# A change to a kernel

A Trainium2 kernel in raw Bass. Each change is traced through the code before it is run; then its result is given, and at the end why.

## The inputs

From the reference program:

~~~python
kernel_name = 'mk_macaron_d1_jaxref_r8_6294f9'
~~~

The reference program's inputs, by name, type and shape:

~~~text
L0_attn_u: float32 [2, 1024, 512]
L0_attn_Lambda_ri: float32 [64, 2]
L0_attn_p_ri: float32 [64, 2]
L0_attn_q_ri: float32 [64, 2]
L0_attn_Vc_ri: float32 [64, 64, 2]
L0_attn_Ct_ri: float32 [1, 64, 2]
L0_attn_Bp: float32 [64, 1]
L0_attn_D: float32 [1]
L0_attn_log_step: float32 [1]
L0_ffn_gate_q: int32 [1376, 512]
L0_ffn_gate_scale: float32 [1376]
L0_ffn_gate_A: float32 [512, 32]
L0_ffn_gate_B: float32 [32, 1376]
L0_ffn_up_q: int32 [1376, 512]
L0_ffn_up_scale: float32 [1376]
L0_ffn_up_A: float32 [512, 32]
L0_ffn_up_B: float32 [32, 1376]
L0_ffn_down_q: int32 [512, 1376]
L0_ffn_down_scale: float32 [512]
L0_ffn_down_A: float32 [1376, 32]
L0_ffn_down_B: float32 [32, 512]
~~~

## The kernel

This version passes the check below. Parts that the changes do not touch are left out, as marked.

~~~python
from contextlib import ExitStack
import concourse.bass as bass
from concourse import mybir
ALU = mybir.AluOpType
ACT = mybir.ActivationFunctionType
F32, F16, I32 = mybir.dt.float32, mybir.dt.float16, mybir.dt.int32
P = 128
Q_ZERO, Q_STEP, LR_SCALE, EPS = 7.5, 0.005, 0.02, 1e-5
Z_SCALE = 2.0 ** 9
A_SCALE = B_SCALE = 2.0 ** 8
P_SCALE = 2.0 ** 4
# ... lines 12 to 17 stand in the diff
    I = gq_d.shape[1]
    R = b_d.shape[0] // 4
    NS = state_d.shape[0]
    KH = H // P
    M = -(-I // P)
    LAST = I - (M - 1) * P
    SUBS = T // P
    TILES = T // 512
    N2 = 2 * TILES
    TS = 4
    L = H
    HH = H // 2
    HALF = HH + 2 * R
# ... lines 31 to 34 left out
    FAST = 2
    CONV_IN = 2
    T3, B22, B11, B21, T1, T4, T2 = range(7)
# ... lines 38 to 44 left out
    with ExitStack() as ctx:
        def sb(name, shape, dt=F32):
            return ctx.enter_context(nc.sbuf_tensor(name, shape, dt))
        def sem(name):
            return ctx.enter_context(nc.semaphore(name))
        pair = [ctx.enter_context(nc.psum_tensor(f"banks{2 * i}_{2 * i + 1}", [P, 2, 512], F32)) for i in range(4)]
        bank = [pair[i // 2][:, i % 2, :] for i in range(8)]
# ... lines 52 to 58 left out
        X = sb("X", [P, SUBS, H])
# ... lines 60 to 62 left out
        a_w = sb("a_w", [P, KH, 4 * R], F16)
        gb_w = sb("gb_w", [P, I], F16)
        ub_w = sb("ub_w", [P, I], F16)
        db_w = sb("db_w", [P, H], F16)
        scales = sb("scales", [P, 2, M])
        d_scale = sb("d_scale", [P, H])
        xT_all = sb("xT", [P, 14 * HH])
# ... lines 70 to 72 left out
        work = sb("work", [P, 4096])
        ring = sb("ring", [P, 7552])
        PT = sb("PT", [P, 2, 512], F16)
# ... lines 76 to 92 left out
        lam, pv, lv, bp = (state[:, 0:2], state[:, 2:4], state[:, 4:8].rearrange("n (i c) -> n i c", i=2),
                           state[0:NS, 8:9])
        vct = sb("vct", [NS, 2, P])
# ... lines 96 to 99 left out
        rr = sb("rr", [P, 2, 2])
# ... lines 101 to 113 left out
        def view(flat, start, n, *free, dt=F32):
            size = 1
            for d in free:
                size *= d
            words = size if dt != F16 else size // 2
            piece = flat[0:n, start:start + words]
            if dt != F32:
                piece = piece.bitcast(dt)
            if len(free) > 1:
                dims = "abcd"[:len(free)]
                piece = piece.rearrange(f"p ({' '.join(dims)}) -> p {' '.join(dims)}",
                                        **dict(zip(dims[1:], free[1:])))
            return piece
        xT = view(xT_all, 0, P, 2, 14, HH, dt=F16)
        zs = view(zs_all, 0, P, 7, HH)
        z16 = view(z16_all, 0, P, 2, 2, 7, HH, dt=F16)
        xT_plain = view(xT_all, 0, P, 2, KH, 512, dt=F16)
        zs_plain = view(zs_all, 0, P, 2, H)
        z16_plain = view(z16_all, 0, P, TS, 2, H, dt=F16)
        hT = view(hT_all, 0, P, M, 2, 512, dt=F16)
        t_up = [view(work, 1024 * s, P, 2, HH) for s in range(2)]
        t_gate = [view(work, 1024 * s + 512, P, 2, HH) for s in range(2)]
# ... lines 136 to 142 stand in the diff
        gq_raw = view(ring, 0, P, KH, I, dt=I32)
        up_raw = [view(hT_all, m0 * 512, P, KH, min(m1 * P, I) - m0 * P, dt=I32) for m0, m1 in CHUNKS]
        DQ = 7
        dq_early = [view(ring, KH * I, P, 4, H, dt=I32), view(xT_all, 2048, P, DQ - 4, H, dt=I32)]
        dq_late = view(ring, 0, P, M - DQ, H, dt=I32)
        def dq_raw(m):
            return dq_early[0][:, m, :] if m < 4 else dq_early[1][:, m - 4, :] if m < DQ else dq_late[:, m - DQ, :]
        omega = view(ring, 2048, P, 3, L // 2)
# ... lines 151 to 156 stand in the diff
            ring[:, 3072:3072 + TS * H].bitcast(F16).rearrange("p (j a k t) -> p j a k t", j=TS, a=2, k=KH)
        toep16, dsum = view(ring, 5760, P, 2, L, dt=F16), view(ring, 6656, P, H)
        s_x = [sem(f"x_sub{j}_loaded") for j in range(TS)]
        s_xrest = [sem(f"x_rest_part{c}_loaded") for c in range(2)]
        s_q = [sem(f"gate_up_chunk{c}_loaded") for c in range(len(CHUNKS))]
        s_dq = [sem(f"down_part{c}_loaded") for c in range(2)]
# ... lines 163 to 169 stand in the diff
        s_tab = sem("tables_loaded")
        s_released = sem("transpose_released")
# ... lines 172 to 178 left out
        s_scales = sem("scales_ready")
        s_ahi = sem("low_rank_a_hi_ready")
        s_aw = sem("low_rank_a_ready")
        s_bhi = [sem(f"low_rank_b_{g}_hi_ready") for g in ("gate", "up")]
        s_bw = sem("low_rank_b_ready")
# ... lines 184 to 189 left out
        s_bmm = sem("s4_b_mm")
        s_bread = sem("s4_b_copied")
# ... lines 192 to 203 left out
        class Ffn:
            def __init__(self):
                def s(what):
                    return sem(f"ffn_{what}")
# ... lines 208 to 211 left out
                self.z_d, self.z_t = s("z_differences"), s("z_sums")
                self.zq_hi, self.zq_lo = s("z_quarters_hi"), s("z_quarters_lo")
# ... lines 214 to 219 stand in the diff
                self.pd_mm, self.pd_hi, self.pd_stack = s("pd_mm"), s("pd_hi"), s("pd_stack")
                self.pd_t, self.pd_out = s("pd_transposed"), s("PdT_ready")
# ... lines 222 to 241 left out
        def after(eng, semaphore, count):
            if count > 0:
                eng.wait_ge(semaphore, count)
        def p_bank(n, i):
            return bank[4 + i % 3] if n == 0 else bank[1] if n <= FAST else bank[2]
# ... lines 247 to 250 left out
        def _(sp):
            for j in range(TS):
                sp.dma_start(X[:, j, :], x_v[:, j, :]).then_inc(s_x[j], 16)
            gq_v = gq_d.rearrange("(k p) i -> p k i", p=P)
            uq_v = uq_d.rearrange("(k p) i -> p k i", p=P)
            for c, (m0, m1) in enumerate(CHUNKS):
# ... lines 257 to 265 stand in the diff
            sp.dma_start(d_scale[:, :], ds_d.partition_broadcast(P)).then_inc(s_lrd, 16)
            for part, (m0, m1) in zip(dq_early, ((0, 4), (4, DQ))):
                sp.dma_start(part, dq_d[m0 * P:m1 * P, :].rearrange("(m p) h -> p m h", p=P)).then_inc(s_dq[0], 16)
            for half in range(2):
                at = slice(half * NS, (half + 1) * NS)
                sp.dma_start(state[at, :], state_d[:, 0:9]).then_inc(s_kin, 16)
                sp.dma_start(vct[:, :, at], state_d[:, 9:].rearrange("n (c m) -> n c m", c=2)).then_inc(s_kin, 16)
            sp.dma_start(opk[:, :, 0:2], opk_d[:, :, 0:2]).then_inc(s_kin, 16)
            sp.dma_start(opk[1:P, :, 2:4], opk_d[1:P, :, 0:2]).then_inc(s_kin, 16)
# ... lines 275 to 280 stand in the diff
                         dq_d[DQ * P:(M - 1) * P, :].rearrange("(m p) h -> p m h", p=P)).then_inc(s_dq[1], 16)
            sp.dma_start(dq_late[0:LAST, M - 1 - DQ, :], dq_d[(M - 1) * P:I, :]).then_inc(s_dq[1], 16)
            for half in range(2):
                sp.dma_start(omega[half * NS:(half + 1) * NS, :, half:],
                             omega_d[:, half:L // 2].partition_broadcast(NS)).then_inc(s_omega, 16)
            sp.dma_start(omega[NS:P, :, 0:1], omega_d[:, L // 2:L // 2 + 1].partition_broadcast(NS),
                         allow_slow_non_contiguous=True).then_inc(s_omega, 16)
            def p_transpose(n, i):
                cols = slice(sub(n, i) * P, sub(n, i) * P + P)
                sp.wait_ge(f.p_stack, n * TS + i + 1)
                if n <= FAST:
                    sp.wait_ge(f.ul_mm, n * M)
                else:
                    sp.wait_ge(f.lr_up, block(n, 0))
                sp.sem_inc(s_released, 1)
                sp.dma_start(PT[:, :, cols], p_stack[:, i % 2, :, :, :].rearrange("p g a r -> p (g a r)"),
                             transpose=True).then_inc(f.PT[i % 2], 16)
            def x_transposes(n):
                for j in range(TS):
                    sp.wait_ge(f.z16, n * TS + j + 1)
                    sp.sem_inc(s_released, 1)
                    sp.dma_start(xT_plain[:, :, :, j * P:(j + 1) * P].rearrange("p a k t -> p (a k) t"),
                                 z16_plain[:, j, :, :].rearrange("p a h -> p (a h)"), transpose=True)\
                        .then_inc(f.xT[j], 16)
# ... lines 305 to 366 left out
        def _(pool):
# ... lines 368 to 381 left out
            def cast_gate(c):
                cols = slice(CHUNKS[c][0] * P, min(CHUNKS[c][1] * P, I))
                pool.wait_ge(s_q[c], 32)
                pool.tensor_scalar(gw[:, :, cols], gq_raw[:, :, cols], -Q_ZERO, 1.0, ALU.add, ALU.mult)\
                    .then_inc(s_gcast, 1)
# ... lines 387 to 437 left out
            def z_low(n, j, half):
                q, ops = 2 * (n - FAST) + j, (slice(0, 4), slice(4, 7))[half]
                pool.wait_ge(f.zq_hi, 4 * q + 3 + half)
                pool.tensor_tensor(z16[:, j, 1, ops, :], zs[:, ops, :], z16[:, j, 0, ops, :], ALU.subtract)\
                    .then_inc(f.zq_lo, 1)
            ln_rstd(0, 0, 1, 2)
            pool.wait_ge(s_ahi, 2)
# ... lines 445 to 454 stand in the diff
                    ln_rstd(1, 0, 1)
                if m in (0, DQ):
                    pool.wait_ge(s_dq[m // DQ], 32)
                pool.tensor_scalar(dw[0:rows[m], m, 0:H], dq_raw(m)[0:rows[m], :], -Q_ZERO, 1.0,
                                   ALU.add, ALU.mult).then_inc(s_dcast, 1)
# ... lines 460 to 472 left out
            for n in range(FAST, N2):
                more, c = n + 1 < N2, conv_group(n)
# ... lines 475 to 496 left out
        def _(act):
            act.dma_start(step_in[:, :], step_d.partition_broadcast(P)).then_inc(s_step_in, 16)
            act.dma_start(a_raw, a_d.rearrange("(k p) r -> p k r", p=P)).then_inc(s_lr, 16)
            act.dma_start(scales[:, :, :], scales_d).then_inc(s_scale_in, 16)
            act.wait_ge(s_step_in, 16)
# ... lines 502 to 508 stand in the diff
                    act.wait_ge(f.PT[i % 2], (n - 1) * 32 + i // 2 * 16)
# ... lines 510 to 516 stand in the diff
                act.wait_ge(f.p_t0, j + 1)
                nc.scalar.activation(PT[:, :, j * P:(j + 1) * P],
                                     bank[7][:, 0:P].bitcast(F16).rearrange("p (a t) -> p a t", a=2),
                                     ACT.Copy).then_inc(f.PT0, 1)
            def pd_high(n, j):
# ... lines 522 to 524 left out
                for slot, col in ((0, 0), (3, 0), (2, R)):
                    last = nc.scalar.activation(pd_stack[:, j % 2, slot, :], acc(j)[:, 1, HH + col:HH + col + R],
                                                ACT.Copy, scale=1.0 / (H_SCALE * A_SCALE))
                last.then_inc(f.pd_hi, 1)
            def pd_copy(n, j):
                act.wait_ge(f.pd_t, n * TS + j + 1)
                after(act, f.dl_mm, n * TS + j)
                nc.scalar.activation(PdT[:, j * P:(j + 1) * P], aux_banks(n)[0][:, 0:P // 2].bitcast(F16), ACT.Copy)\
                    .then_inc(f.pd_out, 1)
            def x_out(j, k, bank_t):
                act.wait_ge(f.tp0, k + 1)
                nc.scalar.activation(xT_plain[:, :, :, j * P:(j + 1) * P],
                                     bank[bank_t][:, :].bitcast(F16).rearrange("p (a k t) -> p a k t", a=2, k=KH),
                                     ACT.Copy).then_inc(f.xT0[j], 1)
# ... lines 539 to 550 left out
            def sum_silu(n, m):
# ... lines 552 to 554 left out
                nc.scalar.activation(silu[0:r, b, :].rearrange("p (c t) -> p c t", c=2), gate_sums(m), ACT.Silu,
                                     scale=LR_OUT).then_inc(f.silu[b], 1)
            def z_high(n, j, i):
                q, k = 2 * (n - FAST) + j, n * TS + 2 * j + 2
                ops = (slice(1, 3), slice(3, 5), slice(0, 1), slice(5, 7))[i]
# ... lines 560 to 570 left out
                nc.scalar.activation(z16[:, j, 0, ops, :], zs[:, ops, :], ACT.Copy).then_inc(f.zq_hi, 1)
            def conv_norm(i):
                act.wait_ge(c_nb, i // TS + 1)
                after(act, c_z16, i - 1)
                nc.scalar.activation(czs[:, i % 2, :], X[:, i, :], ACT.Identity, bias=c_bias[:, i:i + 1],
                                     scale=c_rstd[:, i:i + 1]).then_inc(c_zs, 1)
            def conv_high(i):
# ... lines 578 to 580 left out
                nc.scalar.activation(cz16[:, q, 0, :], czs[:, i % 2, :], ACT.Copy).then_inc(c_zhi, 1)
            def plain_blocks(n):
                for m in range(M):
# ... lines 584 to 588 left out
                    act.wait_ge(f.u_mm, n * M + m + 1)
# ... lines 590 to 596 stand in the diff
            def fast_blocks(n, c):
                for m in range(M):
                    s, r, k = m % 2, rows[m], block(n, m)
                    sums = bank[4 * s + 3][0:r, 0:HH]
                    act.wait_ge(f.p1, k + 1)
                    after(act, f.up_s, k - 1)
                    if m == 1:
                        act.wait_ge(f.x_out, n * TS)
# ... lines 605 to 608 left out
                    nc.scalar.activation(t_gate[s][0:r, 1, :], bank[4 * s + 1][0:r, 0:HH], ACT.Copy,
                                         scale=scales[0:r, 0, m:m + 1]).then_inc(f.t5, 1)
# ... lines 611 to 624 left out
            def tile(n):
                more, s4, c = n + 1 < N2, n + 1 == FAST, conv_group(n)
# ... lines 627 to 643 left out
                pd_copy(n, 0)
                if more:
                    p_high(n + 1, 0)
# ... lines 647 to 663 stand in the diff
            def low_rank_a_high():
                act.wait_ge(s_lr, 16)
                nc.scalar.activation(a_w[:, :, 0:2 * R], a_raw, ACT.Copy, scale=A_SCALE).then_inc(s_ahi, 1)
                nc.scalar.activation(a_raw, a_raw, ACT.Copy, scale=A_SCALE).then_inc(s_ahi, 1)
            def cast_up(c):
                act.wait_ge(s_q[c], 32)
# ... lines 670 to 692 stand in the diff
        def _(dve):
            V = nc.vector
            def ln_stats(n, *order):
                for i in order:
                    k, s = n * TS + i, (n * TS + sub(n, i)) % SUBS
                    if n >= TILES:
                        dve.wait_ge(c_out, s + 1)
                    V.bn_stats(stats[:, :], X[:, s, :])
                    dve.drain()
                    V.bn_aggr(meanvar[:, i, :], stats[:, :]).then_inc(f.agg, 1)
                    dve.wait_ge(f.agg, k + 1)
                    V.tensor_scalar(veps[:, i, :], meanvar[:, i, 1:2], EPS, 1.0 / Z_SCALE ** 2,
                                    ALU.add, ALU.mult).then_inc(f.var, 1)
            def ln_scale(n, j):
                b, k = j % 2, n * TS + j
                after(dve, f.z16, k - 1)
                dve.wait_ge(f.rstd, k + 1)
                V.tensor_scalar(zs_plain[:, b, :], X[:, k % SUBS, :], meanvar[:, j, 0:1], rstd[:, j, :],
                                ALU.subtract, ALU.mult).then_inc(f.zs, 1)
            def ln_high(n, j):
                dve.wait_ge(f.zs, n * TS + j + 1)
                if n == 1:
                    dve.wait_ge(f.tp0, j + 1)
                V.tensor_copy(z16_plain[:, j, 0, :], zs_plain[:, j % 2, :]).then_inc(f.zhi, 1)
# ... lines 717 to 720 left out
            def ln_apply(n, j):
                ln_scale(n, j)
                ln_high(n, j)
                ln_low(n, j)
            def x_out(j, k, bank_t):
                dve.wait_ge(f.tp0, k + 1)
                V.tensor_copy(xT_plain[:, :, :, j * P:(j + 1) * P],
                              bank[bank_t][:, :].bitcast(F16).rearrange("p (a k t) -> p a k t", a=2, k=KH))\
                    .then_inc(f.xT0[j], 1)
# ... lines 730 to 737 left out
            def z_differences(n, j):
# ... lines 739 to 743 left out
                V.tensor_tensor(zs[:, T4, :], zs[:, T1, :], zs[:, T4, :], ALU.subtract).then_inc(f.z_t, 1)
            def z_sums(n, j):
# ... lines 746 to 748 left out
                V.tensor_tensor(zs[:, T3, :], zs[:, B22, :], zs[:, T3, :], ALU.subtract).then_inc(f.z_t, 1)
            def z_step(n, m):
                if m in (0, 1):
                    ln_stats(n, m)
                elif m in (5, 6):
                    ln_stats(n, m - 3)
                elif m in (2, 8):
                    z_apply(n, m // 8)
                elif m in (3, 9):
# ... lines 758 to 767 stand in the diff
                dve.wait_ge(f.pd_hi, n * TS + j + 1)
                V.scalar_tensor_tensor(pd_stack[:, j % 2, 1, :], acc(j)[:, 1, HH:HH + R],
                                       1.0 / (H_SCALE * A_SCALE), pd_stack[:, j % 2, 0, :],
                                       ALU.mult, ALU.subtract).then_inc(f.pd_stack, 1)
            def h_product(n, m, up):
# ... lines 773 to 783 left out
            def up_scaled(n, m):
# ... lines 785 to 787 left out
                V.scalar_tensor_tensor(up_sums(m), up_sums(m), scales[0:r, 1, m:m + 1], t_up[s][0:r, :, :],
                                       ALU.mult, ALU.add).then_inc(f.up_s, 1)
# ... lines 790 to 801 left out
            def down_add(n, j):
# ... lines 803 to 807 left out
                V.scalar_tensor_tensor(dsum[:, :], aux_banks(n)[1][:, :], 0.5 * LR_SCALE / B_SCALE,
                                       dtmp[:, b, :], ALU.mult, ALU.add).then_inc(f.dsum, 1)
                dve.wait_ge(f.dsum, k + 1)
                V.tensor_tensor(X[:, s, :], X[:, s, :], dsum[:, :], ALU.add).then_inc(f.x_out, 1)
                if n < TILES and j < 3:
                    conv_stats(n, j)
            def conv_stats(n, j):
                s = n * TS + j
                dve.wait_ge(f.x_out, s + 1)
# ... lines 817 to 821 left out
                V.tensor_scalar(c_veps[:, s:s + 1], c_meanvar[:, 1:2], EPS, 1.0 / Z_SCALE ** 2,
                                ALU.add, ALU.mult).then_inc(c_var, 1)
            def plain_blocks(n):
                for m in range(M):
# ... lines 826 to 843 stand in the diff
                        z_step(n + 1, m)
# ... lines 845 to 868 left out
            def tile(n):
                more, s4, c = n + 1 < N2, n + 1 == FAST, conv_group(n)
                (plain_blocks if n < FAST else fast_blocks)(n)
# ... lines 872 to 886 stand in the diff
                down_add(n, 1)
                if n == 0:
                    weight_sum(2, 0, 1)
# ... lines 890 to 894 left out
                down_read(n, 2)
# ... lines 896 to 918 stand in the diff
                last = slice(3 * R, 4 * R)
                V.tensor_scalar(d_scale[:, :], d_scale[:, :], 0.5 * Q_STEP / H_SCALE, None, ALU.mult)
                V.tensor_scalar(db_w[:, :], db_raw, B_SCALE, None, ALU.mult).then_inc(s_dhi, 1)
                dve.wait_ge(s_dhi, 1)
                V.scalar_tensor_tensor(db_w[last, :], db_raw[last, :], B_SCALE, db_w[last, :],
                                       ALU.mult, ALU.subtract)
            def down_a():
                V.tensor_scalar(dw[:, :, H:H + R], da_raw, A_SCALE, None, ALU.mult).then_inc(s_dhi, 1)
                dve.wait_ge(s_dhi, 2)
                V.scalar_tensor_tensor(dw[:, :, H + R:H + 2 * R], da_raw, A_SCALE, dw[:, :, H:H + R],
                                       ALU.mult, ALU.subtract).then_inc(s_dw, 1)
            steps = [0]
            def link(ins):
                steps[0] += 1
                ins.then_inc(s_k, 1)
# ... lines 934 to 940 stand in the diff
                dve.wait_ge(s_vzero, 2)
                link(V.tensor_copy(rr[:, :, 1], pv))
                for i in range(2):
                    lr, li = lv[:, i, 0:1], lv[:, i, 1:2]
                    V.tensor_scalar(vt[:, 0, :], rr[:, 1, :], li, None, ALU.mult)
                    link(V.tensor_scalar(vt[:, 1, :], rr[:, 0, :], li, None, ALU.mult))
                    V.scalar_tensor_tensor(wv[:, 2 * i:2 * i + 2], rr[:, 0, :], lr, vt[:, 0, :],
                                           ALU.mult, ALU.add)
                    link(V.scalar_tensor_tensor(wv[:, 4 + 2 * i:6 + 2 * i], rr[:, 1, :], lr, vt[:, 1, :],
                                                ALU.mult, ALU.subtract))
                for half in range(2):
                    at, c = slice(half * NS, (half + 1) * NS), 8 * half
                    V.tensor_copy(w1[at, c:c + 8], wv[at, :])
                    V.tensor_copy(w2[at, c:c + 4], wv[at, 4:8])
                    V.tensor_scalar(w2[at, c + 4:c + 8], wv[at, 0:4], -1.0, None, ALU.mult).then_inc(s_vectors, 1)
# ... lines 956 to 958 left out
            def weight_sum(i, *halves):
                out, a, b, op = ((S1, GATE1, GATE2, ALU.add), (S3, UP1, GATE1, ALU.subtract),
                                 (S2, S1, UP1, ALU.subtract), (S4, UP2, S2, ALU.subtract))[i]
                for k in halves:
                    if i == 0 and k == 0:
                        dve.wait_ge(s_gcast, len(CHUNKS))
                        dve.wait_ge(s_ucast, len(CHUNKS))
                    after(dve, s_wsum, (0, 0, 2, 6)[i])
                    V.tensor_tensor(w[:, out + k, :], w[:, a + k, :], w[:, b + k, :], op).then_inc(s_wsum, 1)
            def product(o, ar, ai, br, bi):
                V.tensor_tensor(cw[:, 12, :], ar, br, ALU.mult)
                V.tensor_tensor(cw[:, 13, :], ai, bi, ALU.mult)
                V.tensor_tensor(cw[:, 14, :], ar, bi, ALU.mult)
                link(V.tensor_tensor(cw[:, 15, :], ai, br, ALU.mult))
                V.tensor_tensor(cw[:, o, :], cw[:, 12, :], cw[:, 13, :], ALU.subtract)
                link(V.tensor_tensor(cw[:, o + 1, :], cw[:, 14, :], cw[:, 15, :], ALU.add))
# ... lines 975 to 1022 left out
            def conv_add(i):
# ... lines 1024 to 1026 left out
                V.scalar_tensor_tensor(X[:, i, :], c_bank[i % TS][:, :], k_scale[:, 0:1], X[:, i, :],
                                       ALU.mult, ALU.add).then_inc(c_out, 1)
# ... lines 1029 to 1038 left out
            ln_scale(0, 0)
            x_stats(2)
# ... lines 1041 to 1063 stand in the diff
        def _(pe):
            mm = nc.tensor.matmul
            def x_transpose(j, k, bank_t):
# ... lines 1067 to 1070 left out
                for a in range(2):
                    for c in range(KH):
                        last = nc.tensor.transpose(dst[:, a, c, :], z16_plain[:, j, a, c * P:(c + 1) * P],
                                                   ident16[:, :])
                last.then_inc(f.tp0, 1)
            def p_product(n, i):
                s = sub(n, i)
                if n == 0:
                    pe.wait_ge(f.xT0[i], 1)
                elif n < FAST:
                    pe.wait_ge(f.xT[i], n * 16)
                else:
# ... lines 1083 to 1097 stand in the diff
                after(pe, f.PT0, j)
                for g in range(2):
                    last = nc.tensor.transpose(bank[7][:, g * P // 2:(g + 1) * P // 2].bitcast(F16),
                                               p_stack[:, j % 2, g, :, :].rearrange("p a r -> p (a r)"), ident16[:, :])
                last.then_inc(f.p_t0, 1)
            def h_ready(n, m):
                if m == 0:
                    for last in (M - 4, M - 5):
                        pe.wait_ge(f.hlo[last % 2], uses(n, last) + 1)
                if m >= M - 3:
                    pe.wait_ge(f.hlo[m % 2], uses(n, m) + 1)
            def down_pass(n, j, c, blocks):
                width, src = (HALF, HH)[c], (slice(HH, H + 2 * R), slice(0, HH))[c]
# ... lines 1111 to 1116 left out
                for m in blocks:
# ... lines 1118 to 1121 left out
                    for a in range(2):
                        last = mm(acc(j)[:, 1 - c, 0:width], hT[0:rows[m], m, a, j * P:(j + 1) * P],
                                  dw[0:rows[m], m, src], start=(m == 0 and a == 0),
                                  stop=(m == M - 1 and a == 1))
                if blocks[-1] == M - 1:
                    last.then_inc((f.pd_mm, f.d_mm[j % 2])[c], 1)
# ... lines 1128 to 1140 left out
            def low_rank(n, g, m):
                b, r, cols = m % 2, rows[m], slice(m * P, m * P + rows[m])
                if m == 0 and g == 0:
                    if n == 0:
                        pe.wait_ge(f.PT0, TS)
# ... lines 1146 to 1153 stand in the diff
                    pe.wait_ge((f.tg, f.tu)[g][b], uses(n, m) + 1)
                    mm(dst[0:r, :], wb[:, cols], PT[:, g, :], start=False, stop=True,
                       skip_group_check=True).then_inc(done, 1)
                else:
                    sums, ready, done = ((gate_sums(m), f.gate_s, f.lr_gate), (up_sums(m), f.up_s, f.lr_up))[g]
                    pe.wait_ge(ready, block(n, m) + 1)
                    for c in range(2):
                        last = mm(sums[:, c, :], wb[:, cols], PT[:, g, c * HH:(c + 1) * HH], start=False, stop=True,
                                  skip_group_check=True)
                    last.then_inc(done, 1)
            def product(n, g, m):
                b, r, cols = m % 2, rows[m], slice(m * P, m * P + rows[m])
                wg, dst, done = ((gw, gate_bank[b], f.g_mm), (uw, up_bank[b], f.u_mm))[g]
# ... lines 1167 to 1174 stand in the diff
                    pe.wait_ge((s_gcast, s_ucast)[g], 1 + sum(m >= m1 for _, m1 in CHUNKS))
                for c in range(KH):
                    for a in range(2):
                        last = mm(dst[0:r, :], wg[:, c, cols], xT_plain[:, a, c, :],
# ... lines 1179 to 1190 stand in the diff
                    for a in range(2):
                        last = mm(dst[0:r, 0:HH], w[:, blocks + k, cols], xT[:, a, 2 * op + k, :],
                                  start=(first and k == 0 and a == 0), stop=(k == 1 and a == 1),
                                  skip_group_check=True)
                return last
            def fast_blocks(n):
                c = conv_group(n - 1)
                for m in range(M):
                    s, k = m % 2, block(n, m)
                    up_1, up_2, gate_1, gate_2 = bank[4 * s:4 * s + 4]
                    if m == 0:
                        for j in range(2):
                            pe.wait_ge(f.xTq[j], 32 * (n - FAST + 1))
# ... lines 1204 to 1217 left out
                    part(m, up_2, S1, T1, True).then_inc(f.p5, 1)
                    pe.wait_ge(f.t11, k + 1)
                    part(m, gate_2, S2, T2, False).then_inc(f.p6, 1)
# ... lines 1221 to 1229 left out
                    part(m, up_2, S4, B22, False).then_inc(f.p3, 1)
                    pe.wait_ge(f.t12, k + 1)
                    part(m, gate_2, S3, T3, False).then_inc(f.p7, 1)
            def tile(n):
                more, s4, c = n + 1 < N2, n + 1 == FAST, conv_group(n)
                (plain_blocks if n < FAST else fast_blocks)(n)
                if n == 0:
                    pe.wait_ge(s_dw, 1)
                EARLY, LATE, ALL = range(0, M - 2), range(M - 2, M), range(M)
                down_pass(n, 0, 0, EARLY)
# ... lines 1240 to 1245 stand in the diff
                down_pass(n, 1, 0, LATE)
                down_pass(n, 0, 1, LATE)
                if more:
# ... lines 1249 to 1259 stand in the diff
                if c is not None:
                    conv_product(c * TS)
                down_pass(n, 2, 0, EARLY)
                if more:
                    p_product(n + 1, 1)
# ... lines 1265 to 1281 left out
                if more:
                    p_product(n + 1, 3)
                pd_transpose(n, 3)
                if n == 0:
# ... lines 1286 to 1291 stand in the diff
                pe.wait_ge(f.d_read[0], 2)
                for k in range(2):
                    cols, at = slice(16 * k, 16 * k + 16), slice(k * P, (k + 1) * P)
                    mm(bank[7][:, cols], res[:, 0, at], w1[:, :], start=True, stop=False)
                    last = mm(bank[7][:, cols], res[:, 1, at], w2[:, :], start=False, stop=True)
                last.then_inc(s_cauchy, 1)
            def kernel_row():
                pe.wait_ge(s_fold, 1)
                pe.wait_ge(s_tab, 80)
                for k in range(2):
                    for c in range(2):
                        last = mm(bank[0][0:1, :], fold[:, 4 + c, k:k + 1], tab[:, c, k, :],
                                  start=(k == 0 and c == 0), stop=(k == 1 and c == 1))
                last.then_inc(s_row, 1)
            def conv_product(i):
# ... lines 1307 to 1310 left out
                for k in range(KH):
                    for a, t in (0, 0), (1, 0), (0, 1):
                        last = mm(c_bank[q][:, k * P:L], czT[:, q, a, k, :], toep16[:, t, 0:L - k * P],
                                  start=(k == 0 and a == 0 and t == 0), stop=(k == KH - 1 and t == 1))
                last.then_inc(c_mm, 1)
            pe.wait_ge(s_ident, 2)
            def warm(count):
                for _ in range(count):
                    mm(bank[7][:, P:2 * P], ident16[:, :], ident16[:, :], start=True, stop=True)
            def first_products(j):
                pe.wait_ge(f.xT0[j], 1)
                cols = slice(j * P, (j + 1) * P)
                for g, wg in enumerate((gw, uw)):
                    pe.wait_ge((s_gcast, s_ucast)[g], 1)
                    for c in range(KH):
                        for a in range(2):
                            last = mm(bank[g][:, cols], wg[:, c, 0:P], xT_plain[:, a, c, cols],
                                      start=(j == 0 and c == 0 and a == 0), stop=(c == KH - 1 and a == 1),
# ... lines 1329 to 1353 stand in the diff
def kernel(**inputs):
    import numpy as _np
# ... lines 1356 to 1359 left out
    H = a["L0_attn_u"].shape[-1]
    I = a["L0_ffn_gate_q"].shape[0]
    M = -(-I // P)
# ... lines 1363 to 1402 left out
~~~

## The check

Each version is built for the chip and then run in the instruction-level simulator with its race detector on. The run must end, and the outputs must be finite and agree with the reference within bounds. A version can fail by a data race, a semaphore race, a deadlock, NaN or inf, wrong values, a read of memory that it has not written, or a refusal by the build. The simulator fills memory that was never written with NaN and refuses most reads of bytes that still belong to an earlier tile.

## Change 1, to the kernel above

~~~diff
--- before.py
+++ after.py
@@ -12,6 +12,7 @@
 H_SCALE = 2.0 ** 2
 LR_OUT = LR_SCALE / (P_SCALE * B_SCALE)
 CHUNKS = [(0, 2), (2, 5), (5, 8), (8, 11)]
+B_FIRST = 2 * P
 def s4_macaron(nc, x_d, state_d, step_d, gq_d, uq_d, dq_d, scales_d, ds_d, a_d, b_d, da_d, db_d,
                omega_d, opk_d, tab_d, out_d):
     T, H = x_d.shape
@@ -136,7 +137,8 @@
         dtmp = view(work, 1024, P, 2, H)
         silu = view(work, 2048, P, 2, 512)
         h32 = view(work, 3072, P, 2, 512)
-        b_raw = view(work, 0, P, 2, I)
+        b_raw = X[:, 2 * TS:SUBS, :].rearrange("p s h -> p (s h)")[:, 0:2 * I].rearrange("p (g i) -> p g i", g=2)
+        b_parts = (slice(0, B_FIRST), slice(B_FIRST, I))
         a_raw = view(z16_all, 2048, P, KH, 2 * R)
         da_raw = view(z16_all, 2304, P, M, R)
         db_raw = view(z16_all, 2656, P, H)
@@ -151,6 +153,7 @@
         den, dsq, res = (view(ring, at, P, 2, L // 2) for at in (2816, 3328, 3840))
         tab = view(ring, 0, P, 2, 2, L)
         k_row, k_pad = view(ring, 4352, 1, L), view(ring, 5120, 1, 2, P + L, dt=F16)
+        p32, p_b11 = view(ring, 7168, P, 4 * R), view(ring, 7296, P, 4 * R)
         cz16 = view(ring, 0, P, TS, 2, H, dt=F16)
         czs = view(ring, 2048, P, 2, H)
         czT = view(ring, 3072, P, TS, 2, KH, P, dt=F16) if False else \
@@ -163,7 +166,7 @@
         s_scale_in = sem("gate_up_scales_loaded")
         s_step_in = sem("log_step_and_d_loaded")
         s_lr = sem("low_rank_a_loaded")
-        s_lrb = [sem(f"low_rank_b_{g}_loaded") for g in ("gate", "up")]
+        s_lrb = [[sem(f"low_rank_b_{g}_part{c}_loaded") for g in ("gate", "up")] for c in range(2)]
         s_lrd = sem("low_rank_down_loaded")
         s_kin = sem("s4_inputs_loaded")
         s_omega = sem("omega_loaded")
@@ -214,6 +217,7 @@
                 self.tp0, self.xT0 = s("first_x_transposed"), [s(f"first_xT{j}_ready") for j in range(4)]
                 self.xT = [s(f"xT_sub{j}_ready") for j in range(4)]
                 self.xTq = two("xT_quarters_ready")
+                self.p_b11, self.p_sum = s("p_b11_copied"), s("p_summed")
                 self.p_mm, self.p_hi, self.p_stack = s("p_mm"), s("p_hi"), s("p_stack")
                 self.p_t0, self.PT0 = s("first_p_transposed"), s("first_PT_ready")
                 self.PT = two("PT_ready")
@@ -257,9 +261,9 @@
                 cols = slice(m0 * P, min(m1 * P, I))
                 sp.dma_start(gq_raw[:, :, cols], gq_v[:, :, cols]).then_inc(s_q[c], 16)
                 sp.dma_start(up_raw[c], uq_v[:, :, cols]).then_inc(s_q[c], 16)
-                if c == 0:
+                if c < 2:
                     for g in range(2):
-                        sp.dma_start(b_raw[:, g, :], b_d[:, g, :]).then_inc(s_lrb[g], 16)
+                        sp.dma_start(b_raw[:, g, b_parts[c]], b_d[:, g, b_parts[c]]).then_inc(s_lrb[c][g], 16)
             sp.dma_start(X[:, TS:2 * TS, :], x_v[:, TS:2 * TS, :]).then_inc(s_xrest[0], 16)
             sp.dma_start(da_raw, da_d).then_inc(s_lrd, 16)
             sp.dma_start(db_raw, db_d).then_inc(s_lrd, 16)
@@ -275,6 +279,7 @@
             for out, k in (2, 2), (3, 1):
                 sp.dma_start(opk[0:1, :, out:out + 1], opk_d[0:1, :, k:k + 1],
                              allow_slow_non_contiguous=True).then_inc(s_kin, 16)
+            sp.wait_ge(s_bw, 4)
             sp.dma_start(X[:, 2 * TS:SUBS, :], x_v[:, 2 * TS:SUBS, :]).then_inc(s_xrest[1], 16)
             sp.wait_ge(s_gcast, len(CHUNKS))
             sp.dma_start(dq_late[:, 0:M - 1 - DQ, :],
@@ -445,10 +450,12 @@
             pool.tensor_tensor(a_w[:, :, 2 * R:4 * R], a_raw, a_w[:, :, 0:2 * R], ALU.subtract).then_inc(s_aw, 1)
             ln_rstd(0, 3)
             cast_gate(0)
+            cast_gate(1)
             for g, wb in enumerate((gb_w, ub_w)):
-                pool.wait_ge(s_lrb[g], 16)
-                pool.tensor_scalar(wb[:, :], b_raw[:, g, :], B_SCALE, 0.0, ALU.mult, ALU.add).then_inc(s_bhi[g], 1)
-            for c in range(1, len(CHUNKS)):
+                pool.wait_ge(s_lrb[1][g], 16)
+                pool.tensor_scalar(wb[:, b_parts[1]], b_raw[:, g, b_parts[1]], B_SCALE, 0.0, ALU.mult, ALU.add)\
+                    .then_inc(s_bhi[g], 1)
+            for c in range(2, len(CHUNKS)):
                 cast_gate(c)
             for m in range(M):
                 if m == DQ:
@@ -502,7 +509,11 @@
             nc.scalar.activation(a_step[:, 0:1], step_in[:, 0:1], ACT.Exp, scale=-1.0).then_inc(s_exp, 1)
             nc.scalar.activation(first_silu[:, :], step_in[0:NS, 0:1], ACT.Silu)
             def p_high(n, i):
-                act.wait_ge(f.p_mm, n * TS + i + 1)
+                if n < FAST:
+                    act.wait_ge(f.p_mm, n * TS + i + 1)
+                else:
+                    act.wait_ge(f.p_sum, (n - FAST) * TS + i + 1)
+                src = p_bank(n, i) if n < FAST else p32
                 if n * TS + i < TS + 2:
                     after(act, f.p_t0, n * TS + i - 1)
                 else:
@@ -510,7 +521,7 @@
                 for slot, part in ((0, 0), (3, 0), (2, 1)):
                     last = nc.scalar.activation(
                         p_stack[:, i % 2, :, slot, :],
-                        p_bank(n, i)[:, part * 2 * R:(part + 1) * 2 * R].rearrange("p (g r) -> p g r", g=2),
+                        src[:, part * 2 * R:(part + 1) * 2 * R].rearrange("p (g r) -> p g r", g=2),
                         ACT.Copy, scale=P_SCALE / (Z_SCALE * A_SCALE))
                 last.then_inc(f.p_hi, 1)
             def p_out(j):
@@ -590,7 +601,10 @@
                     scaled(up_bank[b][0:r, :], 1, m).then_inc(f.tu[b], 1)
                     if m:
                         h_high(n, m - 1)
-                    if n == 0 and m in (0, 2, 4):
+                    if n == 0 and m == 0:
+                        p_out(2)
+                        p_out(3)
+                    if n == 0 and m in (2, 4):
                         cast_up(1 + m // 2)
                     if n + 1 == FAST and 3 <= m <= 6:
                         z_high(n + 1, 0, m - 3)
@@ -647,17 +661,17 @@
                 if s4:
                     act.wait_ge(s_row, 1)
                     nc.scalar.activation(k_row, bank[0][0:1, :], ACT.Copy).then_inc(s_rcopy, 1)
+                pd_copy(n, 1)
                 if more:
                     p_high(n + 1, 1)
-                pd_copy(n, 1)
                 pd_high(n, 2)
                 pd_copy(n, 2)
                 if more:
                     p_high(n + 1, 2)
                 pd_high(n, 3)
+                pd_copy(n, 3)
                 if more:
                     p_high(n + 1, 3)
-                pd_copy(n, 3)
             def z_first_high(j):
                 act.wait_ge(f.zs, j + 1)
                 nc.scalar.activation(z16_plain[:, j, 0, :], zs_plain[:, j % 2, :], ACT.Copy).then_inc(f.zhi, 1)
@@ -670,23 +684,28 @@
                 cols = slice(CHUNKS[c][0] * P, min(CHUNKS[c][1] * P, I))
                 nc.scalar.activation(uw[:, :, cols], up_raw[c], ACT.Copy, bias=-Q_ZERO)\
                     .then_inc(s_ucast, 1)
+            def low_rank_b_high(g):
+                wb, cols = (gb_w, ub_w)[g], b_parts[0]
+                act.wait_ge(s_lrb[0][g], 16)
+                nc.scalar.activation(wb[:, cols], b_raw[:, g, cols], ACT.Copy, scale=B_SCALE).then_inc(s_bhi[g], 1)
             z_first_high(0)
             low_rank_a_high()
             z_first_high(1)
             x_out(0, 0, 2)
             cast_up(0)
-            x_out(1, 1, 3)
+            z_first_high(2)
             p_high(0, 0)
+            z_first_high(3)
+            p_high(0, 1)
+            low_rank_b_high(0)
+            low_rank_b_high(1)
             x_out(2, 2, 2)
-            p_high(0, 1)
             p_high(0, 2)
             p_out(0)
+            cast_up(1)
+            p_high(0, 3)
             p_out(1)
-            p_high(0, 3)
-            p_out(2)
-            p_out(3)
             act.wait_ge(s_scales, 1)
-            act.wait_ge(s_bw, 2)
             for n in range(N2):
                 tile(n)
         @block_.vector
@@ -758,10 +777,19 @@
                     z_differences(n, m // 9)
                 elif m in (4, 10):
                     z_sums(n, m // 10)
+            def p_sum(n, i):
+                dve.wait_ge(f.p_mm, n * TS + i + 1)
+                after(dve, f.p_hi, n * TS + i)
+                own = slice(4 * R * (1 + i % 2), 4 * R * (2 + i % 2))
+                if i % 2 == 0:
+                    V.tensor_copy(p_b11, p_bank(n, i)[:, 0:4 * R]).then_inc(f.p_b11, 1)
+                    dve.wait_ge(f.p_b11, ((n - FAST) * TS + i) // 2 + 1)
+                V.tensor_tensor(p32, p_bank(n, i)[:, own], p_b11, ALU.add).then_inc(f.p_sum, 1)
             def p_split(n, i):
                 dve.wait_ge(f.p_hi, n * TS + i + 1)
+                src = p_bank(n, i) if n < FAST else p32
                 V.scalar_tensor_tensor(p_stack[:, i % 2, :, 1, :],
-                                       p_bank(n, i)[:, 0:2 * R].rearrange("p (g r) -> p g r", g=2),
+                                       src[:, 0:2 * R].rearrange("p (g r) -> p g r", g=2),
                                        P_SCALE / (Z_SCALE * A_SCALE), p_stack[:, i % 2, :, 0, :],
                                        ALU.mult, ALU.subtract).then_inc(f.p_stack, 1)
             def pd_split(n, j):
@@ -826,18 +854,19 @@
                     dve.wait_ge(f.ul_mm, n * M + m + 1)
                     h_product(n, m, up_bank[m % 2][0:rows[m], :])
                     if n == 0:
-                        if m == 0:
+                        if m == 2:
                             dve.wait_ge(s_xrest[0], 16)
-                        if m in (0, 1):
-                            ln_stats(1, 2 * m, 2 * m + 1)
-                        if m == 2:
+                        if m in (2, 3):
+                            ln_stats(1, 2 * m - 4, 2 * m - 3)
+                        if m == 4:
                             down_b()
-                        if m == 4:
+                        if m in (5, 6, 7, 8):
+                            ln_apply(1, m - 5)
+                        if m == 9:
+                            weight_sum(0, 0, 1)
+                        if m == 10:
                             down_a()
-                        if m in (3, 5, 6, 7):
-                            ln_apply(1, (3, 5, 6, 7).index(m))
-                        if m in (8, 9):
-                            weight_sum(m - 8, 0, 1)
+                            weight_sum(1, 0, 1)
                     else:
                         if m == 0:
                             dve.wait_ge(s_xrest[1], 16)
@@ -872,15 +901,20 @@
                 h_low(n, M - 1)
                 if n == 0:
                     s4_inverse()
+                    s4_b_copy()
+                    s4_vectors()
+                fast = more and n + 1 >= FAST
                 pd_split(n, 0)
                 down_read(n, 0)
                 pd_split(n, 1)
+                if fast:
+                    p_sum(n + 1, 0)
                 if more:
                     p_split(n + 1, 0)
                 down_read(n, 1)
                 down_add(n, 0)
-                if n == 0:
-                    s4_b_copy()
+                if fast:
+                    p_sum(n + 1, 1)
                 if more:
                     p_split(n + 1, 1)
                 pd_split(n, 2)
@@ -896,23 +930,25 @@
                 down_add(n, 2)
                 if c is not None:
                     conv_add(c * TS + 2)
+                if fast:
+                    p_sum(n + 1, 2)
                 if more:
                     p_split(n + 1, 2)
                 pd_split(n, 3)
                 if c is not None:
                     conv_add(c * TS + 3)
-                if n == 0:
-                    s4_vectors()
                 if s4:
                     s4_row_split()
+                if fast:
+                    p_sum(n + 1, 3)
                 if more:
                     p_split(n + 1, 3)
                 down_read(n, 3)
                 down_add(n, 3)
-            def low_rank_b(g):
-                wb, last = (gb_w, ub_w)[g], slice(3 * R, 4 * R)
-                dve.wait_ge(s_bhi[g], 1)
-                V.scalar_tensor_tensor(wb[last, :], b_raw[last, g, :], B_SCALE, wb[last, :],
+            def low_rank_b(part, g):
+                wb, last, cols = (gb_w, ub_w)[g], slice(3 * R, 4 * R), b_parts[part]
+                dve.wait_ge(s_bhi[g], part + 1)
+                V.scalar_tensor_tensor(wb[last, cols], b_raw[last, g, cols], B_SCALE, wb[last, cols],
                                        ALU.mult, ALU.subtract).then_inc(s_bw, 1)
             def down_b():
                 dve.wait_ge(s_lrd, 48)
@@ -934,7 +970,7 @@
                 dve.wait_ge(s_k, steps[0])
             def s4_b_copy():
                 dve.wait_ge(s_bmm, 1)
-                V.tensor_copy(rr[:, :, 0], bank[0][:, 0:2]).then_inc(s_bread, 1)
+                V.tensor_copy(rr[:, :, 0], bank[4][:, 0:2]).then_inc(s_bread, 1)
             def s4_vectors():
                 dve.wait_ge(s_kin, 128)
                 dve.wait_ge(s_bread, 1)
@@ -1041,23 +1077,24 @@
             ln_low(0, 0)
             ln_scale(0, 1)
             x_stats(3)
-            dve.wait_ge(s_scale_in, 16)
-            V.tensor_scalar(scales[:, :, :], scales[:, :, :], Q_STEP / (Z_SCALE * LR_OUT), None, ALU.mult)\
-                .then_inc(s_scales, 1)
             ln_low(0, 1)
             ln_scale(0, 2)
-            ln_high(0, 2)
+            x_out(1, 1, 3)
+            ln_scale(0, 3)
             ln_low(0, 2)
-            ln_scale(0, 3)
-            ln_high(0, 3)
             ln_low(0, 3)
             p_split(0, 0)
             x_out(3, 3, 3)
             p_split(0, 1)
+            dve.wait_ge(s_scale_in, 16)
+            V.tensor_scalar(scales[:, :, :], scales[:, :, :], Q_STEP / (Z_SCALE * LR_OUT), None, ALU.mult)\
+                .then_inc(s_scales, 1)
             p_split(0, 2)
-            low_rank_b(0)
+            low_rank_b(0, 0)
+            low_rank_b(0, 1)
             p_split(0, 3)
-            low_rank_b(1)
+            low_rank_b(1, 0)
+            low_rank_b(1, 1)
             for n in range(N2):
                 tile(n)
         @block_.tensor
@@ -1083,15 +1120,20 @@
                     pe.wait_ge(f.xTq[i // 2], (n - FAST + 1) * 32)
                 if not (n == 0 and i < 3):
                     pe.wait_ge(f.p_stack, i - 2 if n == 0 else n * TS + i)
+                def sums(out, terms):
+                    for t, (x, c) in enumerate(terms):
+                        last = mm(p_bank(n, i)[:, out * 4 * R:(out + 1) * 4 * R], x, a_w[:, c, :], start=(t == 0),
+                                  stop=(t == len(terms) - 1))
+                    return last
+                def half(op, c):
+                    return [(xT[:, a, 2 * op + k, s % 2 * P:(s % 2 + 1) * P], c + k) for k in range(2) for a in range(2)]
                 if n < FAST:
-                    terms = [(xT_plain[:, a, c, s * P:(s + 1) * P], c) for c in range(KH) for a in range(2)]
+                    last = sums(0, [(xT_plain[:, a, c, s * P:(s + 1) * P], c) for c in range(KH) for a in range(2)])
+                elif i % 2 == 0:
+                    sums(0, half(B11, 0))
+                    last = sums(1, half(B21, 2))
                 else:
-                    j = s % 2
-                    ops = ((B11, 0), (B21, 2)) if s < 2 else ((T1, 0), (B11, 0), (B22, 2))
-                    terms = [(xT[:, a, 2 * op + k, j * P:(j + 1) * P], c + k)
-                             for op, c in ops for k in range(2) for a in range(2)]
-                for t, (x, c) in enumerate(terms):
-                    last = mm(p_bank(n, i)[:, 0:4 * R], x, a_w[:, c, :], start=(t == 0), stop=(t == len(terms) - 1))
+                    last = sums(2, half(T1, 0) + half(B22, 2))
                 last.then_inc(f.p_mm, 1)
             def p_transpose(j):
                 pe.wait_ge(f.p_stack, j + 1)
@@ -1146,8 +1188,8 @@
                     else:
                         for b_pt in range(2):
                             pe.wait_ge(f.PT[b_pt], n * 32)
-                if n == 0 and m == 0:
-                    pe.wait_ge(s_bw, g + 1)
+                if n == 0 and m in (0, B_FIRST // P):
+                    pe.wait_ge(s_bw, (1 if m == 0 else 3) + g)
                 wb = (gb_w, ub_w)[g]
                 if n < FAST:
                     dst, done = ((gate_bank[b], f.gl_mm), (up_bank[b], f.ul_mm))[g]
@@ -1167,8 +1209,6 @@
                 after(pe, (f.silu, f.h)[g][b], uses(n, m))
                 if m == 0 and g == 1:
                     pe.wait_ge(f.p_stack, n * TS + TS)
-                if m == 0 and g == 0 and n:
-                    pe.wait_ge(s_bread, 1)
                 if m == 1 and g == 0:
                     after(pe, f.dsum, n * TS)
                 if n == 0:
@@ -1179,12 +1219,19 @@
                                   start=(c == 0 and a == 0), stop=(c == KH - 1 and a == 1))
                 last.then_inc(done, 1)
             def plain_blocks(n):
-                for m in range(M):
+                if n == 0:
+                    product(n, 0, 1)
+                    p_transpose(3)
+                    product(n, 1, 1)
                     for g in range(2):
-                        if n or m:
-                            product(n, g, m)
+                        low_rank(n, g, 0)
+                for m in range(0 if n else 2, M):
+                    for g in range(2):
+                        product(n, g, m)
                         if m:
                             low_rank(n, g, m - 1)
+                    if n == 0 and m == M - 2:
+                        state_b()
             def part(m, dst, blocks, op, first, ks=(0, 1)):
                 r, cols = rows[m], slice(m * P, m * P + rows[m])
                 for k in ks:
@@ -1240,6 +1287,8 @@
                 for g in range(2):
                     low_rank(n, g, M - 1)
                 down_pass(n, 0, 1, EARLY)
+                if n == 0:
+                    pe.wait_ge(s_bread, 1)
                 down_pass(n, 1, 0, EARLY)
                 down_pass(n, 1, 1, EARLY)
                 down_pass(n, 0, 0, LATE)
@@ -1249,11 +1298,6 @@
                     p_product(n + 1, 0)
                 pd_transpose(n, 0)
                 down_pass(n, 1, 1, LATE)
-                if n == 0:
-                    pe.wait_ge(s_kin, 128)
-                    for v in range(2):
-                        last = mm(bank[0][:, v:v + 1], vct[:, v, :], bp, start=True, stop=True)
-                    last.then_inc(s_bmm, 1)
                 down_low(n, 0)
                 if s4:
                     kernel_row()
@@ -1286,6 +1330,11 @@
                     cauchy()
                 down_pass(n, 3, 1, LATE)
                 down_low(n, 3)
+            def state_b():
+                pe.wait_ge(s_kin, 128)
+                for v in range(2):
+                    last = mm(bank[4][:, v:v + 1], vct[:, v, :], bp, start=True, stop=True)
+                last.then_inc(s_bmm, 1)
             def cauchy():
                 pe.wait_ge(s_res, 2)
                 pe.wait_ge(s_vectors, 2)
@@ -1329,25 +1378,24 @@
                                       skip_group_check=True)
                     if j == TS - 1:
                         last.then_inc((f.g_mm, f.u_mm)[g], 1)
-            warm(60)
+            warm(96)
             x_transpose(0, 0, 2)
-            warm(12)
+            warm(28)
             x_transpose(1, 1, 3)
             pe.wait_ge(s_aw, 1)
             p_product(0, 0)
+            p_product(0, 1)
             first_products(0)
             x_transpose(2, 2, 2)
-            p_product(0, 1)
+            first_products(1)
             x_transpose(3, 3, 3)
-            first_products(1)
             p_product(0, 2)
             p_transpose(0)
-            p_transpose(1)
             first_products(2)
             p_product(0, 3)
+            p_transpose(1)
             first_products(3)
             p_transpose(2)
-            p_transpose(3)
             for n in range(N2):
                 tile(n)
 _OUT = ((2, 1024, 512), "float32")
~~~

### Trace

1. The diff, hunk by hunk.
 - `B_FIRST` = 256. `b_raw` moves from `work` to `X[:, 8:SUBS]`, and `b_parts` splits its columns.
 - `p32` is ring words 7168 to 7296 and `p_b11` is 7296 to 7424 (with R = 32). `s_lrb` becomes a 2x2 set. New semaphores `f.p_b11`, `f.p_sum`.
 - SP: the b loads go in two parts, and a wait `s_bw` >= 4 precedes the late X load.
 - Pool: `cast_gate(1)` moves ahead, then only part 1 of b is scaled. ACT scales part 0.
 - ACT: `p_high` reads `p32` for n >= 2; `p_out(2)`, `p_out(3)` move into block 0; `pd_copy` goes ahead of `p_high`; the prologue is reordered.
 - DVE: `p_sum` is added, the n = 0 side work is rescheduled over m, `s4_b_copy` and `s4_vectors` move ahead, and the state column is read from bank 4.
 - PE: `p_product` is split into column groups, `s_bw` waits change, `plain_blocks(0)` is reordered, `state_b` writes bank 4 at m = M-2, and a `s_bread` wait comes before `down_pass(n, 1, 0, EARLY)`. The prologue is reordered.

2. Space and sharing of `b_raw`. `X[:, 2 * TS:SUBS, :]` is loaded by the existing code, and M = 11 follows from the last chunk (8, 11), so 2I is at most 2816 words. The late X load waits `s_bw` >= 4. Each `s_bw` step comes after a DVE read, and DVE has by then waited `s_bhi` >= 2 for both g, so Pool and ACT reads precede it. The overwrite is closed by `sp.wait_ge(s_bw, 4)`.

3. Can `dve.wait_ge(s_bhi[g], part + 1)` with part 0 be met by Pool's increment in place of ACT's? Both engines increment `s_bhi[g]`, and nothing orders those two increments. DVE, however, runs `p_split(0, 2)` first, which waits `f.p_hi` >= 3. ACT raises that in `p_high(0, 2)`, issued after both `low_rank_b_high` calls, and the Trainium skill's PSUM page calls ScalarE's queue strict FIFO. ACT's increment is therefore already in the count by then. The value-1 wait looks covered, though thinly; value 2 needs both increments.

4. `p_sum` for n = 2. Even i: columns 0:128 hold B11 and 128:256 hold B21. i = 0 gives `own` = 128:256, and `f.p_b11` is awaited at 1; i = 2 awaits 2; n = 3, i = 0 awaits 3. Odd i takes 256:384. The `p32` overwrite waits `f.p_hi` >= n*4+i, so ACT's read of the last piece is done, and DVE's own read in `p_split` is covered through `f.p_stack`, which `p_product(n, i)` awaits before it raises the `f.p_mm` that `p_sum` waits for. `p_product(n, i)` waits `f.p_stack` >= n*4+i, so the bank is not written while `p_sum` reads it. One PSUM input per instruction is legal. Ring words 7168 up were `dq_early`, consumed in tile 0. This closes.

5. Prologue. ACT's `p_high(0, 3)` waits `f.p_t0` >= 2, which is `p_transpose(1)`; that needs `f.PT0` >= 1 from `p_out(0)`, issued earlier. `p_product(0, 3)` into bank 4 waits `f.p_stack` >= 1. `p_product(0, 1)` needs DVE's `x_out(1, 1, 3)`, which needs only `f.tp0` >= 2. `z_first_high(2)` needs `ln_scale(0, 2)`, which needs `f.z16` >= 1. No cycle shows.

6. Block 0. `p_transpose(3)` needs `f.PT0` >= 3, so ACT's `p_out(2)` must run; ACT reaches it after `f.u_mm` >= 1 from `first_products(3)`, earlier on PE. `low_rank(0, g, 0)` then needs `f.PT0` >= 4. ACT's lines before `f.u_mm` are left out, so a wait there on the low-rank result cannot be excluded, but the printed lines show none.

7. Bank 4 in `state_b`. `cauchy` writes bank 7 after `f.d_read[0]` >= 2, so even j appears to own banks 6 and 7, and odd j 4 and 5. The `s_bread` wait before the first odd pass fits that. The old readers of bank 4 ended by `f.p_stack` >= 4 in `p_transpose(3)`. No conflict is shown.

8. The n = 0 side work on DVE, by m: 2 and 3 `ln_stats(1, ...)`; 4 `down_b`; 5 to 8 `ln_apply`; 9 `weight_sum(0, 0, 1)`; 10 `down_a()` and `weight_sum(1, 0, 1)`. `down_a` formerly ran at m = 4. Its last instruction carries `.then_inc(s_dw, 1)`. Who waits for `s_dw`, and does DVE reach m = 10 before that?

9. DVE at every m runs `dve.wait_ge(f.ul_mm, n * M + m + 1)` before the side work. At n = 0, m = 0 it needs 1; at m = 4, 5; at m = 10, 11. `f.ul_mm` is raised once per `low_rank(n, 1, m)`.

10. PE at n = 0: `plain_blocks(0)` calls `low_rank(0, g, 0)` explicitly. Then the loop m = 2..10 calls `low_rank(0, g, m - 1)`, which covers 1 to 9. That is 10 increments, so `f.ul_mm` stands at 10 on leaving `plain_blocks`.

11. What does PE do next in `tile(0)`? The printed lines are `if n == 0:` `pe.wait_ge(s_dw, 1)`, then `down_pass(n, 0, 0, EARLY)`, and only after that `for g in range(2): low_rank(n, g, M - 1)`. The eleventh `ul_mm` increment lies behind the `s_dw` wait on the same queue.

12. So PE waits for `s_dw` >= 1, which DVE raises after `f.ul_mm` reaches 11; DVE waits for 11, which PE raises after `s_dw` reaches 1. The only printed increment of `s_dw` is in `down_a`, and its only printed call is at m == 10. With `down_a` at m = 4 the need was only `ul_mm` >= 5, met inside `plain_blocks`. No schedule breaks this cycle, since each engine's queue keeps program order.

13. Remaining places. `pd_copy(n, 1)` before `p_high(n + 1, 1)` needs `pd_transpose(n, 1)`, whose line is left out; `p_product(n + 1, 3)` followed by `pd_transpose(n, 3)` is the printed pattern and gives no cycle. `s_bread` before the odd down pass lies after the point where PE already stops.

14. Ranking. The `s_dw` and `ul_mm` cycle in tile 0 is certain on every schedule. The shared `s_bhi` is only a doubtful point, with ACT's order covering its first wait. The forecast is a hang, with PE stopped at `s_dw` and DVE at `f.ul_mm` >= 11.

Verdict before the run: it deadlocks (chance of passing: 3 in 100).

### Result

The version deadlocked.

~~~text
DeadlockException: Deadlock detected!
simulate(): machine quiescent with 7 timeline(s) still parked — deadlock:
  Core 0: PE waits for DVE, DVE waits for PE.
  Core 0: PE is stuck at I-5066 (EventSemaphore, just before kernel.py:1165): low_rank_down_ready (Sem138) is 0 and must be >= 1. DVE I-2808 (TensorScalarPtr, kernel.py:964) would add 1, but comes 3 instructions after I-2804, where DVE is stuck.
  Core 0: DVE is stuck at I-2804 (EventSemaphore, just before kernel.py:805): ffn_ul_mm (Sem195) is 10 and must be >= 11. PE I-5098 (Matmult, kernel.py:1197) would add 1, but comes 22 instructions after I-5066, where PE is stuck; 11 more instructions would add to it.
  Core 0: PL is stuck at I-472 (TensorTensor, kernel.py:420): s4_inverses_ready (Sem142) is 0 and must be >= 1. DVE I-2814 (Reciprocal, kernel.py:994) would add 1, but comes 7 instructions after I-2804, where DVE is stuck.
  Core 0: SP is stuck at I-105 (EventSemaphore, just before kernel.py:301): ffn_p_stack (Sem182) is 4 and must be >= 5. DVE I-2847 (TensorScalarPtr, kernel.py:791) would add 1, but comes 28 instructions after I-2804, where DVE is stuck; 27 more instructions would add to it.
  Core 0: ACT is stuck at I-1037 (EventSemaphore, just before kernel.py:560): ffn_gl_mm (Sem193) is 10 and must be >= 11. PE I-5096 (Matmult, kernel.py:1197) would add 1, but comes 21 instructions after I-5066, where PE is stuck; 11 more instructions would add to it.
~~~

## Trying a fix

Steps 9 to 12 found this: PE waits for Sem138, raised behind DVE's wait for Sem195 to reach 11, while it is 10. `down_a` must run by m = 9. Step 3's `s_bhi` is changed too, its value-1 wait being covered only thinly: each engine gets one semaphore.

~~~diff
--- before.py
+++ after.py
@@ -183,5 +183,5 @@
         s_ahi = sem("low_rank_a_hi_ready")
         s_aw = sem("low_rank_a_ready")
-        s_bhi = [sem(f"low_rank_b_{g}_hi_ready") for g in ("gate", "up")]
+        s_bhi = [sem(f"low_rank_b_part{c}_hi_ready") for c in range(2)]
         s_bw = sem("low_rank_b_ready")
         s_dhi = sem("low_rank_down_hi_ready")
@@ -455,5 +455,5 @@
                 pool.wait_ge(s_lrb[1][g], 16)
                 pool.tensor_scalar(wb[:, b_parts[1]], b_raw[:, g, b_parts[1]], B_SCALE, 0.0, ALU.mult, ALU.add)\
-                    .then_inc(s_bhi[g], 1)
+                    .then_inc(s_bhi[1], 1)
             for c in range(2, len(CHUNKS)):
                 cast_gate(c)
@@ -688,5 +688,5 @@
                 wb, cols = (gb_w, ub_w)[g], b_parts[0]
                 act.wait_ge(s_lrb[0][g], 16)
-                nc.scalar.activation(wb[:, cols], b_raw[:, g, cols], ACT.Copy, scale=B_SCALE).then_inc(s_bhi[g], 1)
+                nc.scalar.activation(wb[:, cols], b_raw[:, g, cols], ACT.Copy, scale=B_SCALE).then_inc(s_bhi[0], 1)
             z_first_high(0)
             low_rank_a_high()
@@ -864,7 +864,7 @@
                             ln_apply(1, m - 5)
                         if m == 9:
+                            down_a()
                             weight_sum(0, 0, 1)
                         if m == 10:
-                            down_a()
                             weight_sum(1, 0, 1)
                     else:
@@ -948,5 +948,5 @@
             def low_rank_b(part, g):
                 wb, last, cols = (gb_w, ub_w)[g], slice(3 * R, 4 * R), b_parts[part]
-                dve.wait_ge(s_bhi[g], part + 1)
+                dve.wait_ge(s_bhi[part], g + 1)
                 V.scalar_tensor_tensor(wb[last, cols], b_raw[last, g, cols], B_SCALE, wb[last, cols],
                                        ALU.mult, ALU.subtract).then_inc(s_bw, 1)
~~~

At m = 9 DVE needs `f.ul_mm` >= 10, which PE reaches before its `s_dw` wait, so the cycle opens. `down_b` still precedes `down_a`, so the `s_dhi` counts hold, and no semaphore is added. Each `s_bhi` now has one raising engine. The main risk is a fault past this point, in the moved state steps, the `p_sum` path or a left-out line, none of which has yet run to the end. Chance of passing: 80 in 100.

The patched version passed the check.

The run confirms that the patch cures the deadlock; the patched version was not run on a chip. It gives up only `down_a` at m = 10. An m from 4 to 8, after `down_b`, would open this cycle too, but was not run. The `s_bhi` hunks were not tested alone, and no run reported a race there. The `f.p_hi` >= 3 wait in `p_split(0, 2)` already orders ACT's casts before DVE's reads.

## Why change 1 failed

The deciding rule comes from the code: a wait must not stand in its queue ahead of work that the other engine needs before it can raise the awaited semaphore. Before the change, `down_a()` at m = 4 needed only five `f.ul_mm` increments, all issued inside `plain_blocks(0)`. A chip would hang as well: the Trainium skill's page on debugging hangs lists unsatisfiable semaphore waits as a cause.

The trace in hindsight. The forecast was right, and steps 8 to 12 decided it.

Steps 3 and 14 leaned on queue order for the shared `s_bhi`, and that order does cover DVE's reads of ACT's part. In the printed lines Pool's increment is ordered neither after the wait for 1 nor after ACT's increment, but ACT's increment is already known to DVE at that wait, through `f.p_hi` >= 3. The failing run got past that wait and reported only the deadlock. The patched version separates the two engines' counts, so its pass does not settle whether the shared form would pass.

Step 6 and the `pd_transpose(n, 1)` remark in step 13 rested on left-out lines, and step 7 partly on a guess about bank ownership. The patched version leaves those places as they were, so the simulator accepts them there; this settles nothing about the chip.

To carry over. When an instruction that raises a semaphore is moved later in its queue, for instance to a later loop trip, compare the count its engine must wait for ahead of the new place with the increments the other engine can issue before its own wait on that semaphore; the last trip deserves the count first when the other engine's increments run one block behind.
